# A change to a kernel

A Trainium2 kernel in raw Bass. Each change is traced through the code before it is run; then its result is given, and at the end why.

## The inputs

From the reference program:

~~~python
kernel_name = 'mk_gnn_preln_d2_gnn_r8_a7d9f8'
~~~

The reference program's inputs, by name, type and shape:

~~~text
x: float32 [12500, 32]
src: int32 [400000]
dst: int32 [400000]
edge_attr_16: float32 [400000, 16]
edge_weight: float32 [400000]
L0_gnn_W_bond: float32 [16, 1024]
L0_gnn_b_bond: float32 [1024]
L0_gnn_W_ih: float32 [96, 32]
L0_gnn_W_hh: float32 [96, 32]
L0_gnn_b_ih: float32 [96]
L0_gnn_b_hh: float32 [96]
~~~

## The kernel

This version passes the check below. Parts that the changes do not touch are left out, as marked.

~~~python
from contextlib import ExitStack
import concourse.bass as bass
from concourse import mybir
F32 = mybir.dt.float32
BF16 = mybir.dt.bfloat16
I32 = mybir.dt.int32
ALU = mybir.AluOpType
ACT = mybir.ActivationFunctionType
AX = mybir.AxisListType
P = 128
STEPS = 4
CH = 4
NQ = 4
QP = P // NQ
CPT = QP // CH
# ... lines 16 to 18 left out
J3 = P // CPT
GI = 4
GB = 7
# ... lines 22 to 24 left out
K1 = 17
def up(a, b):
    return -(-a // b) * b
class Chain:
    def __init__(self, engine, sem, base=0):
        self.engine, self.sem, self.base, self.n = engine, sem, base, 0
    def __call__(self, instruction):
        instruction.then_inc(self.sem, 1)
        self.n += 1
        self.engine.wait_ge(self.sem, self.base + self.n)
# ... lines 35 to 48 left out
def gnn_program(nc, x, src, dst, attr, weight, w_bond, b_bond, w_ih, w_hh, b_ih, b_hh, out):
    N, D = x.shape
# ... lines 51 to 54 left out
    HG = up(HB, GB)
    NG = HG // GB
# ... lines 57 to 60 left out
    T3 = up(-(-(E + N * (CH - 1)) // P), 2 * GI * J3)
    IT3 = T3 // J3
    QS = T3 * QP
# ... lines 64 to 67 left out
    NT = J3 * CPT
    NGR = IT3 // GI
    GW = GI * NT
# ... lines 71 to 79 left out
    with outer:
        def sem(name):
            return outer.enter_context(nc.semaphore(name))
# ... lines 83 to 120 left out
        with ExitStack() as sort:
# ... lines 122 to 127 left out
            def onehots(eng, out, key, width):
                n = out.shape[1]
                return eng.tensor_tensor(out, iota_b[:, 0:width].unsqueeze(1).broadcast_to([P, n, width]),
                                         key.unsqueeze(2).broadcast_to([P, n, width]), ALU.is_equal)
# ... lines 132 to 144 left out
            with ExitStack() as c1:
# ... lines 146 to 187 left out
                def _(dve):
                    ch = Chain(dve, s_cv, steps_v[0])
# ... lines 190 to 215 left out
                    def build(it, b, i):
                        dve.wait_ge(s_cnt, it + 1)
                        st_ = Chain(dve, s_cv, it * 3 + base)
# ... lines 219 to 230 left out
                def _(act):
                    act.wait_ge(s_split, 2)
                    def build(it, b, i):
# ... lines 234 to 237 left out
                        for u in range(J1):
                            last = act.activation(dist[:, u, :], iota_b[:], ACT.Abs, bias=neg[b][:, u:u + 1], scale=1.0)
                        last.then_inc(s_dist, 1)
# ... lines 241 to 244 left out
                def _(pe):
# ... lines 246 to 249 left out
                    def count(it, b, i):
                        pe.wait_ge(s_oh_v, it + 1)
                        pe.wait_ge(s_oh_a, it + 1)
                        for u in range(J1):
                            pe.matmul(pnode_s[:, 0:HB], oh_s[b][:, u, :], oh_hs[b][:, u, :], start=False, stop=False, skip_group_check=True)
                            last = pe.matmul(pnode_d[:, 0:HB], oh_d[b][:, u, :], oh_hd[b][:, u, :], start=False, stop=False, skip_group_check=True)
                        last.then_inc(s_cnt, 1)
# ... lines 257 to 263 left out
            with ExitStack() as c2:
# ... lines 265 to 284 left out
                def _(dve):
                    ch = Chain(dve, s_cv, steps_v[0])
                    one = ones_f[:, 0:1].broadcast_to([P, HB])
# ... lines 288 to 296 left out
                    ch(dve.tensor_tensor_scan(starts[:], one, t1[:], 0.0, ALU.mult, ALU.add))
# ... lines 298 to 300 left out
                    ch(dve.tensor_scalar(starts[:], starts[:], float(P), None, ALU.mult))
# ... lines 302 to 319 left out
                    ch(dve.tensor_tensor_scan(first[:], one, colsum[:], 0.0, ALU.mult, ALU.add))
# ... lines 321 to 323 left out
                    ch(dve.tensor_scalar(slots[:], first[:], float(CH), None, ALU.mult))
# ... lines 325 to 331 left out
                    for q in range(NQ - 1):
                        sp_ = spans[:, q, 0:HB]
                        ch(dve.scalar_tensor_tensor(out=sp_, in0=t1[:], scalar=float(QC * (q + 1)), in1=has_edges[:, 0:HB],
                                                    op0=ALU.is_ge, op1=ALU.mult))
                        ch(dve.scalar_tensor_tensor(out=sp_, in0=first[:], scalar=float(QC * (q + 1)), in1=sp_,
                                                    op0=ALU.is_lt, op1=ALU.mult))
                    ch(dve.tensor_scalar(t1[:], has_edges[:, 0:HB], -float(BIG), float(BIG), ALU.mult, ALU.add))
# ... lines 339 to 371 left out
            with ExitStack() as c3:
# ... lines 373 to 403 left out
                LS = QP.bit_length() - 1
                L3 = J3.bit_length() - 1
# ... lines 406 to 498 left out
                def _(dve):
                    KP = 18
                    AHEAD = 3
                    c0 = Chain(dve, s_v3)
                    c0(dve.memset(row[0][:, :, W_ONE], 1.0))
                    c0(dve.memset(row[1][:, :, W_ONE], 1.0))
                    for u in range(J1):
                        c0(dve.tensor_scalar(row_of[:, u, :], part_f[0:2 * J1, 0:1].broadcast_to([2 * J1, P]), float(u), float(P),
                                             ALU.is_equal, ALU.mult))
                        c0(dve.scalar_tensor_tensor(out=row_of[:, u, :], in0=part_f[0:2 * J1, 0:1].broadcast_to([2 * J1, P]),
# ... lines 509 to 514 left out
                    def take_keys(it, b):
# ... lines 516 to 520 left out
                        dve.scalar_tensor_tensor(out=key_f[b][:, 2, :], in0=key_f[b][:, 1, :], scalar=float(P), in1=key_f[b][:, 0, :],
                                                 op0=ALU.mult, op1=ALU.add).then_inc(s_kv, 1)
# ... lines 523 to 526 left out
                    def place_r3_a(ch, b):
# ... lines 528 to 532 left out
                        ch(dve.scalar_tensor_tensor(out=si[:], in0=quarter[:], scalar=-float(QS), in1=slot[:],
                                                    op0=ALU.mult, op1=ALU.add))
                    def place_r3_b(ch, b):
                        ch(dve.tensor_scalar(ti[:], si[:], LS, J3 - 1, ALU.logical_shift_right, ALU.bitwise_and))
                        ch(dve.tensor_copy(slot[:], ti[:]))
                        ch(dve.scalar_tensor_tensor(out=quarter[:], in0=quarter[:], scalar=float(QP * J3), in1=slot[:],
                                                    op0=ALU.mult, op1=ALU.add))
                    def place_r3_c(ch, b):
                        ch(dve.tensor_scalar(ti[:], si[:], QP - 1, L3, ALU.bitwise_and, ALU.logical_shift_left))
# ... lines 542 to 566 left out
                    def body(it, b, i, first):
                        ch = Chain(dve, s_v3, (it - 1) * KP + base) if not first else None
                        for u in range(J1):
                            t, k = it * J1 + u, ring(b, u)
                            dve.wait_ge(s_bx, t + 1)
                            dve.tensor_tensor_reduce(out=junk[:], in0=nextb[:, 0:HB], in1=o_bd[b][:, u, :], scale=1.0, scalar=0.0,
                                                     op0=ALU.mult, op1=ALU.add, accum_out=bpos[b][:, u:u + 1]).then_inc(s_bxr, 1)
                            dve.wait_ge(s_same, t + 1)
                            dve.scalar_tensor_tensor(out=psame[k][:, 0:P], in0=psame[k][:, 0:P], scalar=key_f[b][:, 2, u:u + 1],
                                                     in1=after_b[:], op0=ALU.is_equal, op1=ALU.mult,
# ... lines 577 to 584 left out
                            dve.tensor_tensor_reduce(out=plook[k][:, 0:HB], in0=plook[k][:, 0:HB], in1=o_hi[b][:, u, :],
                                                     scale=1.0, scalar=0.0, op0=ALU.mult, op1=ALU.add,
# ... lines 587 to 591 left out
                    last = IT1 - 1
                    ch = Chain(dve, s_v3, last * KP + base)
                    for n in range(len(stages)):
                        place_stage(n, ch, last, last % 2, last // 2)
# ... lines 596 to 614 left out
        with lay:
            sb, _ = alloc(lay)
            cat = sb("agg_h_one", [P, HG, 2 * D + 2])
            wb = sb("w_bond_blocks", [P, K1, P])
            wx = sb("w_gru", [2 * D + 2, 4 * D])
            mask4 = sb("chunk_of_row", [P, CPT])
# ... lines 621 to 631 left out
            def norm_relu(dve, ch, xin, xout, tmp):
                ch(dve.tensor_reduce(mean[:], xin, AX.X, ALU.add))
                ch(dve.tensor_scalar(mean[:], mean[:], 1.0 / D, None, ALU.mult))
                ch(dve.tensor_tensor(tmp, xin, mean[:].unsqueeze(2).broadcast_to([P, HG, D]), ALU.subtract))
                ch(dve.tensor_tensor(xout, tmp, tmp, ALU.mult))
                ch(dve.tensor_reduce(var[:], xout, AX.X, ALU.add))
                ch(dve.tensor_scalar(var[:], var[:], 1.0 / D, EPS, ALU.mult, ALU.add))
# ... lines 639 to 642 left out
                ch(dve.tensor_tensor(tmp, tmp, mean[:].unsqueeze(2).broadcast_to([P, HG, D]), ALU.mult))
# ... lines 644 to 646 left out
            with ExitStack() as c6:
                sb, pb = alloc(c6)
                wl = sb("w_bond_rows", [P, K1, D])
                wlt = sb("w_bond_cols", [P, K1, D])
# ... lines 651 to 656 left out
                block = c6.enter_context(nc.Block())
                @block.sync
                def _(sp):
                    sp.wait_ge(s_xz, 1)
                    n = 1
                    sp.dma_start(xs[:, 0:FULL, :], node_rows(x, FULL * P)).then_inc(s_x, 16)
                    if REST:
                        sp.dma_start(xs[0:REST, FULL, :], x[FULL * P:N, :]).then_inc(s_x, 16)
                        n = 2
                    sp.wait_ge(s_wz, 1)
                    for q in range(NQ):
                        rows = wl[q * D:(q + 1) * D]
                        sp.dma_start(rows[:, 0:KA, :], w_bond.rearrange("k (i j) -> i k j", j=D)).then_inc(s_w, 16)
                        sp.dma_start(rows[:, KA, :], b_bond.rearrange("(i j) -> i j", j=D)).then_inc(s_w, 16)
                    sp.dma_start(wg[0:D], w_ih.rearrange("(b g) j -> g b j", g=D)).then_inc(s_w, 16)
                    sp.dma_start(wg[D:2 * D], w_hh.rearrange("(b g) j -> g b j", g=D)).then_inc(s_w, 16)
                    sp.dma_start(wx[2 * D:2 * D + 1, 0:3 * D], b_ih.rearrange("(a g) -> a g", a=1)).then_inc(s_w, 16)
                    sp.dma_start(wx[2 * D + 1:2 * D + 2, 0:2 * D], b_hh[0:2 * D].rearrange("(a g) -> a g", a=1)).then_inc(s_w, 16)
                    sp.dma_start(wx[2 * D + 1:2 * D + 2, 3 * D:4 * D], b_hh[2 * D:3 * D].rearrange("(a g) -> a g", a=1)).then_inc(s_w, 16)
                    sp.wait_ge(s_xz, 2)
                    sp.dma_start(node_rows(ht, HG * P), cat[:, :, D:2 * D]).then_inc(s_h0, 16)
                    sp.wait_ge(s_h0, 16)
                @block.scalar
                def _(act):
                    act.wait_ge(s_sq, 1)
                    act.sqrt(var[:], var[:]).then_inc(s_sqd, 1)
                @block.vector
                def _(dve):
                    ch = Chain(dve, s_cv, steps_v[0])
                    ch(dve.memset(xs[:, FULL:HG, :], 0.0)) if FULL < HG else None
                    dve.sem_inc(s_xz, 1)
                    ch(dve.memset(wx[:], 0.0))
                    dve.sem_inc(s_wz, 1)
                    ch(dve.memset(wb[:], 0.0))
                    ch(dve.memset(cat[:], 1.0))
                    ch(dve.tensor_copy(pni[:], part_f[:]))
                    ch(dve.tensor_scalar(pni[:], pni[:], QP - 1, CH.bit_length() - 1, ALU.bitwise_and, ALU.logical_shift_right))
                    ch(dve.tensor_copy(pn[:], pni[:]))
                    ch(dve.tensor_scalar(mask4[:], iota1_f[:, 0:CPT], -1.0, pn[:, 0:1], ALU.add, ALU.is_equal))
                    dve.wait_ge(s_x, 16 * (2 if REST else 1))
                    norm_relu(dve, ch, xs[:], cat[:, :, D:2 * D], tmp[:])
                    dve.sem_inc(s_xz, 1)
                    dve.wait_ge(s_w, 16 * (2 * NQ + 5))
                    ch(dve.transpose(wlt[:].rearrange("p k j -> p (k j)"), wl[:].rearrange("p k j -> p (k j)")))
                    for q in range(NQ):
                        a = q * D
                        ch(dve.tensor_copy(wb[a:a + D, :, a:a + D], wlt[a:a + D]))
                    ch(dve.transpose(wgt[:].rearrange("p k j -> p (k j)"), wg[:].rearrange("p k j -> p (k j)")))
                    ch(dve.tensor_copy(wx[0:D, 0:3 * D], wgt[0:D].rearrange("p k j -> p (k j)")))
                    ch(dve.tensor_copy(wx[D:2 * D, 0:2 * D], wgt[D:2 * D, 0:2].rearrange("p k j -> p (k j)")))
                    ch(dve.tensor_copy(wx[D:2 * D, 3 * D:4 * D], wgt[D:2 * D, 2]))
                    steps_v[0] += ch.n
            s_rec = [sem(f"rec3_loaded{j}") for j in range(GI)]
            s_hg = [sem(f"h_gathered{j}") for j in range(GI)]
            s_fl = [sem(f"carry_flags_loaded{b}") for b in range(2)]
            s_a = sem("a_made")
            s_hb = sem("h_spread")
            s_t = sem("outer_in_psum")
            s_ts = sem("outer_copied")
            s_msg = sem("messages")
            s_scan = sem("scanned")
            s_tr = sem("scan_transposed")
            s_sc = sem("scan_copied")
            s_st = [sem(f"scan_stored{b}") for b in range(2)]
            s_cr = sem("carries_loaded")
            s_g = [sem(f"sums_gathered{g}") for g in range(NG)]
            s_agg = sem("aggregated")
            s_catt = sem("cat_transposed")
            s_ct = sem("cat_t_copied")
            s_gate = sem("gates_in_psum")
            s_sig = sem("sigmoid_done")
            s_pre = sem("pre_tanh")
            s_tanh = sem("tanh_done")
            s_new = sem("h_new")
            s_hw = sem("h_stored")
            s_v6 = sem("step_chain")
            rows3 = r3.rearrange("(i p u) w -> i p (u w)", p=P, u=J3)
            st_rows = st.rearrange("(q i c) d -> i c q d", q=NQ, c=NT)
            flag_rows = flags.rearrange("(q g c) w -> g (w q) c", q=NQ, c=GW)
            GPB = 2
            NB = J3 // GPB
            RING = 4
            KC = K1 * CPT
            with ExitStack() as c7:
                sb, pb = alloc(c7)
                rec = [sb(f"rec3_{j}", [P, J3, W3]) for j in range(GI)]
                hb = [sb(f"h_rows{j}", [P, J3, D]) for j in range(GI)]
                hq = [sb(f"h_by_quarter{b}", [P, J3, NQ, D]) for b in range(2)]
                am = [sb(f"a_masked{b}", [P, J3, K1, CPT]) for b in range(2)]
                ts = [sb(f"outer_sums{b}", [P, K1, GW]) for b in range(2)]
                fl = [sb(f"carry_flags{b}", [P, GW]) for b in range(2)]
                sc = [sb(f"scan{b}", [P, GW]) for b in range(2)]
                sct = [sb(f"scan_t{b}", [P, GI, P]) for b in range(2)]
                cr = sb("carries", [P, NQ - 1, D])
                crt = sb("carry_tmp", [P, GB, D])
                ct = sb("cat_t", [2 * D + 2, GB, P])
                rz = sb("rz", [P, GB, 2 * D])
                tn = sb("tn", [P, GB, D])
                tw = sb("tw", [P, GB, D])
                sums = ts[0][:].rearrange("p k c -> p (k c)")[:, 0:HG * D].rearrange("p (h d) -> p h d", d=D)
                pt = [pb(f"outer{k}", [P, 512]) for k in range(RING)]
# ... lines 758 to 763 stand in the diff
                        body(s)
                def groups_of_step(eng, s, body):
                    body(s * IT3, s * NGR, 0, 0, 0, True)
                    body(s * IT3 + GI, s * NGR + 1, 1, 0, 1, False)
                    with eng.Fori(1, NGR // 2) as i:
                        body(s * IT3 + i * (2 * GI), s * NGR + i * 2, 0, i, i * 2, False)
                        body(s * IT3 + i * (2 * GI) + GI, s * NGR + i * 2 + 1, 1, i, i * 2 + 1, False)
                @block.sync
                def _(sp):
                    def step(s):
                        def group(n0, ng, b, i, g, first):
                            for j in range(GI):
                                sp.wait_ge(s_a, n0 + j + 1)
                                sp.wait_ge(s_hb, n0 + j + 1)
                                sp.dma_start(rec[j][:], rows3[bass.ds(g * GI + j, 1)].rearrange("a p w -> (a p) w")).then_inc(s_rec[j], 16)
                            sp.wait_ge(s_scan, ng + 1)
                            sp.dma_start(fl[b][:], flag_rows[bass.ds(g, 1)].rearrange("a q c -> (a q) c")
                                         .unsqueeze(1).broadcast_to([NQ, QP, GW])).then_inc(s_fl[b], 16)
                        groups_of_step(sp, s, group)
                        for b in range(2):
                            sp.wait_ge(s_st[b], s * (32 * NGR) + 32 * NGR)
                        for q in range(NQ - 1):
                            sp.dma_start(cr[:, q, :], st[QC * (q + 1) - 1:QC * (q + 1), :].broadcast_to([P, D])).then_inc(s_cr, 16)
                        for g in range(NG):
                            sp.wait_ge(s_new, s * NG + g + 1)
                            sp.dma_start(ht[g * GB * P:(g + 1) * GB * P].rearrange("(h l) d -> l h d", l=P),
                                         cat[:, g * GB:(g + 1) * GB, D:2 * D]).then_inc(s_hw, 16)
                        sp.wait_ge(s_hw, s * (16 * NG) + 16 * NG)
                        hold(sp)
                    nsteps(sp, step)
                @block.gpsimd
                def _(pool):
                    def step(s):
                        pool.wait_ge(s_hw, s * (16 * NG))
                        hold(pool)
                        def group(n0, ng, b, i, g, first):
                            for j in range(GI):
                                pool.wait_ge(s_rec[j], ng * 16 + 16)
                                pool.wait_ge(s_hb, n0 + j + 1)
                                hold(pool)
                                for u in range(J3):
                                    if u % (J3 // 2) == 0 and not (first and j < 2):
                                        pool.wait_ge(s_t, n0 * NB + (j * NB + NB + (NB // 2 if u else 0)))
                                        hold(pool)
                                    pool.indirect_dma_start(
                                        out=hb[j][:, u, :], out_offset=None, in_=ht,
                                        in_offset=bass.IndirectOffsetOnAxis(ap=rec[j][:, u, W_DST:W_DST + 1].bitcast(I32), axis=0)
                                    ).then_inc(s_hg[j], 16)
                        groups_of_step(pool, s, group)
                        for b in range(2):
                            pool.wait_ge(s_st[b], s * (32 * NGR) + 32 * NGR)
                        hold(pool)
                        for g in range(NG):
                            for h in range(g * GB, (g + 1) * GB):
                                pool.indirect_dma_start(
                                    out=sums[:, h, :], out_offset=None, in_=st,
                                    in_offset=bass.IndirectOffsetOnAxis(ap=last_chunk[:, h:h + 1], axis=0)).then_inc(s_g[g], 16)
                    nsteps(pool, step)
# ... lines 822 to 831 stand in the diff
                    def step(s):
                        def make_a(n, ng, j, b):
# ... lines 834 to 847 stand in the diff
                            dve.wait_ge(s_fl[b], uses * 16 + 16)
                            dve.wait_ge(s_scan, ng + 2)
                            dve.wait_ge(s_tr, ng + 1)
                            dve.tensor_tensor_scan(sc[b][:], fl[b][:], pm[:, 0:GW],
                                                   sc[1 - b][:, GW - 1:GW], ALU.mult, ALU.add).then_inc(s_scan, 1)
                        def group(n0, ng, b, i, g, first):
                            for j in range(GI):
                                if j + 1 < GI:
                                    make_a(n0 + j + 1, ng, j + 1, (j + 1) % 2)
                                spread_h(n0 + j, ng, j)
                                if j == 1 and not first:
                                    scan(ng - 1, 1 - b, s * (NGR // 2) + i + b - 1)
                            if b == 0:
                                make_a(n0 + GI, ng + 1, 0, 0)
                        make_a(s * IT3, s * NGR, 0, 0)
                        group(s * IT3, s * NGR, 0, 0, 0, True)
                        group(s * IT3 + GI, s * NGR + 1, 1, 0, 1, False)
                        with dve.Fori(1, NGR // 2) as i:
                            make_a(s * IT3 + i * (2 * GI), s * NGR + i * 2, 0, 0)
                            group(s * IT3 + i * (2 * GI), s * NGR + i * 2, 0, i, i * 2, False)
                            group(s * IT3 + i * (2 * GI) + GI, s * NGR + i * 2 + 1, 1, i, i * 2 + 1, False)
                        scan(s * NGR + NGR - 1, 1, s * (NGR // 2) + NGR // 2 - 1)
# ... lines 870 to 877 stand in the diff
                            agg = cat[:, c, 0:D]
                            ch(dve.tensor_tensor(agg, sums[:, c, :], has_edges[:, c].unsqueeze(2).broadcast_to([P, GB, D]), ALU.mult))
                            for q in range(NQ - 1):
                                ch(dve.tensor_tensor(crt[:], cr[:, q, :].unsqueeze(1).broadcast_to([P, GB, D]),
                                                     spans[:, q, c].unsqueeze(2).broadcast_to([P, GB, D]), ALU.mult))
                                add = dve.tensor_tensor(agg, agg, crt[:], ALU.add)
                                if q < NQ - 2:
                                    ch(add)
                                else:
                                    add.then_inc(s_agg, 1)
                                    dve.wait_ge(s_agg, s * NG + g + 1)
                        def update(g):
                            c = slice(g * GB, (g + 1) * GB)
                            h = cat[:, c, D:2 * D]
                            dve.wait_ge(s_sig, s * NG + g + 1)
                            ch(dve.tensor_tensor(tn[:], rz[:, :, 0:D], pg[:, 0:GB, 3 * D:4 * D], ALU.mult))
                            dve.tensor_tensor(tn[:], tn[:], pg[:, 0:GB, 2 * D:3 * D], ALU.add).then_inc(s_pre, 1)
                            dve.wait_ge(s_tanh, s * NG + g + 1)
                            ch(dve.tensor_tensor(tw[:], h, tn[:], ALU.subtract))
                            ch(dve.tensor_tensor(tw[:], tw[:], rz[:, :, D:2 * D], ALU.mult))
                            dve.tensor_tensor(h, tw[:], tn[:], ALU.add).then_inc(s_new, 1)
                            dve.wait_ge(s_new, s * NG + g + 1)
                        aggregate(0)
                        for g in range(NG):
                            if g + 1 < NG:
                                aggregate(g + 1)
                            update(g)
                        assert ch.n == (2 * (NQ - 1)) * NG + 3 * NG == K, (ch.n, K)
                    nsteps(dve, step)
                @block.tensor
                def _(pe):
                    pe.sem_inc(s_t, 2 * NB)
                    pe.sem_inc(s_msg, 2)
                    pe.sem_inc(s_tr, 2)
                    def step(s):
                        def weigh(ng, b, copied):
                            pe.wait_ge(s_ts, copied)
                            pe.wait_ge(s_scan, ng + 2)
                            for k in range(K1):
                                last = pe.matmul(pm[:, 0:GW], wb[:, k, :], ts[b][:, k, :], start=(k == 0), stop=(k == K1 - 1))
                            last.then_inc(s_msg, 1)
                        def turn_scan(ng, b):
                            pe.wait_ge(s_scan, ng + 3)
                            pe.wait_ge(s_sc, ng + 1)
                            hold(pe)
                            for t in range(GI):
                                last = pe.transpose(px[:, t, :], sc[b][:, t * NT:(t + 1) * NT], ident_f[:])
                            last.then_inc(s_tr, 1)
                        def group(n0, ng, b, i, g_, first):
                            for j in range(GI):
                                pe.wait_ge(s_a, n0 + (j + GI + 1))
                                pe.wait_ge(s_hb, n0 + (j + GI + 1))
                                for g in range(NB):
                                    if g == NB // 2 and j == 0 and not first:
                                        weigh(ng - 1, 1 - b, n0 * NB + RING)
                                    if g == NB // 2 and j == 2 and not first:
                                        turn_scan(ng - 1, 1 - b)
                                    pe.wait_ge(s_ts, n0 * NB + (j * NB + g + 1))
                                    for u in range(g * GPB, (g + 1) * GPB):
                                        at = (u - g * GPB) * KC
                                        last = pe.matmul(pt[g % RING][:, at:at + KC], hq[j % 2][:, u, :, :].rearrange("p q d -> p (q d)"),
                                                         am[j % 2][:, u, :, :].rearrange("p k c -> p (k c)"), start=True, stop=True)
                                    last.then_inc(s_t, 1)
                        groups_of_step(pe, s, group)
                        weigh(s * NGR + NGR - 1, 1, s * (IT3 * NB) + IT3 * NB + RING)
                        turn_scan(s * NGR + NGR - 1, 1)
                        for g in range(NG):
                            pe.wait_ge(s_agg, s * NG + g + 1)
                            pe.wait_ge(s_ct, s * NG + g)
                            for h in range(GB):
                                last = pe.transpose(pt[h // 4][0:2 * D + 2, (h % 4) * P:(h % 4 + 1) * P],
                                                    cat[:, g * GB + h, :], ident_f[:])
                            last.then_inc(s_catt, 1)
                            pe.wait_ge(s_ct, s * NG + g + 1)
                            pe.wait_ge(s_pre, s * NG + g)
                            for h in range(GB):
                                last = pe.matmul(pg[:, h, :], ct[:, h, :], wx[:], start=True, stop=True)
                            last.then_inc(s_gate, 1)
                    nsteps(pe, step)
                @block.scalar
                def _(act):
                    act.sem_inc(s_ts, RING)
                    act.sem_inc(s_sc, 1)
                    def step(s):
# ... lines 962 to 969 left out
                        def group(n0, ng, b, i, g_, first):
                            act.wait_ge(s_msg, ng + 1)
                            for j in range(GI):
                                for g in range(NB):
# ... lines 974 to 976 left out
                                    w = GPB * CPT
                                    at = j * NT + g * w
                                    act.copy(ts[b][:, :, at:at + w].rearrange("p k (u c) -> p u k c", c=CPT),
                                             pt[g % RING][:, 0:GPB * KC].rearrange("p (u k c) -> p u k c", u=GPB, k=K1)
# ... lines 981 to 983 left out
                        for g in range(NG):
                            act.wait_ge(s_catt, s * NG + g + 1)
                            act.wait_ge(s_gate, s * NG + g)
                            act.copy(ct[:, 0:4, :], pt[0][0:2 * D + 2, :].rearrange("p (h l) -> p h l", l=P))
                            act.copy(ct[:, 4:GB, :], pt[1][0:2 * D + 2, 0:(GB - 4) * P].rearrange("p (h l) -> p h l", l=P)).then_inc(s_ct, 1)
                            act.wait_ge(s_gate, s * NG + g + 1)
                            act.wait_ge(s_new, s * NG + g)
                            act.activation(rz[:], pg[:, 0:GB, 0:2 * D], ACT.Sigmoid).then_inc(s_sig, 1)
# ... lines 992 to 1014 left out
            gs_chunks = gs.rearrange("(i k u) d -> i k (u d)", k=NQ * CPT, u=J3)
            sb, _ = alloc(lay)
            xs = sb("x_then_x2", [P, HG, D])
            with ExitStack() as c8:
# ... lines 1019 to 1022 left out
                rec = [sb(f"rec7_{r}", [P, J3, W3]) for r in range(GI)]
                ge = [sb(f"g_of_rows{r}", [P, J3, D]) for r in range(GI)]
                ms = [sb(f"ms{r}", [P, J3, D + 1]) for r in range(GI)]
                ix = [sb(f"ix{r}", [P, J3], I32) for r in range(GI)]
                fx = [sb(f"fx{r}", [P, J3]) for r in range(GI)]
# ... lines 1028 to 1048 left out
                def _(sp):
# ... lines 1050 to 1054 left out
                    def spread(g, b, i):
# ... lines 1056 to 1060 left out
                        sp.dma_start(fl[b][:], flag_rows[bass.ds(g, 1)].rearrange("a q c -> (a q) c")
                                     .unsqueeze(1).broadcast_to([NQ, QP, GW])).then_inc(s_fl2[b], 16)
                    def rows(g, b, i):
                        for j in range(GI):
# ... lines 1065 to 1068 left out
                            sp.dma_start(ge[j][:].rearrange("p u d -> p (u d)"),
                                         gs_chunks[bass.ds(g * GI + j, 1)].rearrange("a k w -> (a k) w")
                                         .unsqueeze(1).broadcast_to([NQ * CPT, CH, J3 * D])).then_inc(s_ge[j], 16)
                    message_groups(sp, spread, rows)
                @block.vector
                def _(dve):
                    ch = Chain(dve, s_cv, steps_v[0])
# ... lines 1076 to 1090 left out
                    ch(dve.tensor_tensor(dis[:], dis[:], deg[:], ALU.mult))
                    ch(dve.tensor_tensor(gt[:], gt[:], dis[:].unsqueeze(2).broadcast_to([P, HG, D]), ALU.mult))
                    dve.sem_inc(s_g7, 1)
                    ch(dve.memset(sv[:], 0.0))
                    for q in range(NQ - 1):
                        ch(dve.tensor_tensor(tmp[:], gt[:], spans[:, q, :].unsqueeze(2).broadcast_to([P, HG, D]), ALU.mult))
# ... lines 1097 to 1103 left out
                    def spread(g, b, i):
# ... lines 1105 to 1108 left out
                        dve.tensor_tensor_scan(gsp[b][:], fl[b][:], pgt[:, 0:GW],
                                               gsp[1 - b][:, GW - 1:GW], ALU.mult, ALU.add).then_inc(s_gsc, 1)
                        dve.wait_ge(s_gsc, g + 3)
                        dve.tensor_copy(gpm[:].rearrange("p j (c u) -> p j u c", c=CPT),
                                        gsp[b][:].rearrange("p (j u c) -> p j u c", j=GI, c=CPT)).then_inc(s_gpm, 1)
                    def rows(g, b, i):
                        for j in range(GI):
                            n = g * GI + j
                            dve.wait_ge(s_rl[j], g * 16 + 16)
                            dve.wait_ge(s_ms[j], g * (16 * J3))
                            dve.tensor_scalar(fx[j][:], rec[j][:, :, W_ONE], -float(BIG), float(BIG), ALU.mult, ALU.add).then_inc(s_mm, 1)
# ... lines 1120 to 1122 left out
                            dve.tensor_tensor(ms[j][:, :, 0:D], ge[j][:],
                                              rec[j][:, :, W_WEIGHT:W_WEIGHT + 1].broadcast_to([P, J3, D]), ALU.mult).then_inc(s_mm, 1)
# ... lines 1125 to 1145 left out
                def _(pe):
# ... lines 1147 to 1150 left out
                    def spread(g, b, i):
# ... lines 1152 to 1154 left out
                        for j in range(GI):
                            last = pe.transpose(pgt[:, j * NT:(j + 1) * NT], gl[b][:, j, :], ident_f[:])
                        last.then_inc(s_gt, 1)
# ... lines 1158 to 1160 left out
                        for j in range(GI):
                            last = pe.transpose(pgb[:, j, :], gpm[:, j, :], ident_f[:])
                        last.then_inc(s_gtb, 1)
                    message_groups(pe, spread, lambda g, b, i: None)
                @block.gpsimd
                def _(pool):
# ... lines 1167 to 1171 left out
                    def rows(g, b, i):
                        for j in range(GI):
                            pool.wait_ge(s_mm, (g * GI + j) * MP + (MP * GI + MP))
                            hold(pool)
                            for u in range(J3):
# ... lines 1177 to 1181 left out
                    for j in range(GI):
                        pool.wait_ge(s_ms[j], 16 * J3 * NGR)
# ... lines 1184 to 1191 left out
            with ExitStack() as c9:
# ... lines 1193 to 1216 left out
                def _(dve):
                    dve.memset(zero[:], 0.0).then_inc(s_z8, 1)
                    def build(it, b, i):
                        dve.wait_ge(s_ldn[b], i * 16 + 16)
                        dve.wait_ge(s_sum, it + 1)
                        for u in range(J2):
                            last = dve.tensor_scalar(on[b][:, u, :], iota1_f[:], mr[b][:, u, D:D + 1], None, ALU.is_equal)
                        last.then_inc(s_on, 1)
                    pairs(dve, IT2, build)
                    dve.wait_ge(s_sum, IT2 + 2)
                    ch = Chain(dve, s_cv, steps_v[0])
                    ch(dve.tensor_tensor(y[:], acc[:, 0:HB * D].rearrange("p (h d) -> p h d", d=D),
                                         dis[:, 0:HB].unsqueeze(2).broadcast_to([P, HB, D]), ALU.mult))
                    dve.tensor_tensor(y[:], y[:], xs[:, 0:HB, :], ALU.add).then_inc(s_y, 1)
                @block.tensor
                def _(pe):
# ... lines 1233 to 1236 left out
                    def body(it, b, i):
                        regs = [hi_registers(pe, pack_d, it * G + g) for g in range(G)]
                        pe.wait_ge(s_on, it + 1)
                        for u in range(J2):
                            last = pe.matmul(acc[:, bass.ds(regs[u // 4][u % 4] * D, D)], on[b][:, u, :], mr[b][:, u, 0:D],
                                             start=False, stop=False, skip_group_check=True)
                        last.then_inc(s_sum, 1)
# ... lines 1244 to 1262 left out
~~~

## The check

Each version is built for the chip and then run in the instruction-level simulator with its race detector on. The run must end, and the outputs must be finite and agree with the reference within bounds. A version can fail by a data race, a semaphore race, a deadlock, NaN or inf, wrong values, a read of memory that it has not written, or a refusal by the build. The simulator fills memory that was never written with NaN and refuses most reads of bytes that still belong to an earlier tile.

## Change 1, to the kernel above

~~~diff
--- before.py
+++ after.py
@@ -758,6 +758,8 @@
                 pm = pb("msg_psum", [P, 512])
                 px = pb("scan_t_psum", [P, GI, P])
                 pg = pb("gates", [P, 8, P])
+                mask_ps = pg[:, GB, 0:CPT]
+                one_ps = pg[:, GB, CPT:CPT + 1]
                 block = c7.enter_context(nc.Block())
                 def nsteps(eng, body):
                     with eng.Fori(0, STEPS) as s:
@@ -822,10 +824,13 @@
                 @block.vector
                 def _(dve):
                     K = 2 * (NQ - 1) * NG + 3 * NG
+                    V0 = 6
                     dve.memset(hq[0][:], 0.0).then_inc(s_v6, 1)
                     dve.memset(hq[1][:], 0.0).then_inc(s_v6, 1)
                     dve.memset(sc[1][:], 0.0).then_inc(s_v6, 1)
-                    dve.wait_ge(s_v6, 3)
+                    dve.tensor_copy(mask_ps, mask4[:]).then_inc(s_v6, 1)
+                    dve.memset(one_ps, 1.0).then_inc(s_v6, 1)
+                    dve.wait_ge(s_v6, V0 - 1)
                     dve.sem_inc(s_a, GI)
                     dve.sem_inc(s_hb, GI)
                     dve.sem_inc(s_scan, 2)
@@ -834,14 +839,15 @@
                             dve.wait_ge(s_rec[j], ng * 16 + 16)
                             dve.wait_ge(s_t, n * NB + NB)
                             dve.tensor_tensor(am[b][:], rec[j][:, :, 0:K1].unsqueeze(3).broadcast_to([P, J3, K1, CPT]),
-                                              mask4[:].unsqueeze(1).unsqueeze(1).broadcast_to([P, J3, K1, CPT]),
+                                              mask_ps.unsqueeze(1).unsqueeze(1).broadcast_to([P, J3, K1, CPT]),
                                               ALU.mult).then_inc(s_a, 1)
                         def spread_h(n, ng, j):
                             dve.wait_ge(s_hg[j], ng * (16 * J3) + 16 * J3)
                             dve.wait_ge(s_t, n * NB + NB)
                             for q in range(NQ):
                                 k = slice(q * QP, (q + 1) * QP)
-                                last = dve.tensor_copy(hq[j % 2][k, :, q, :], hb[j][k, :, :])
+                                last = dve.tensor_tensor(hq[j % 2][k, :, q, :], hb[j][k, :, :],
+                                                         one_ps[k].unsqueeze(2).broadcast_to([QP, J3, D]), ALU.mult)
                             last.then_inc(s_hb, 1)
                         def scan(ng, b, uses):
                             dve.wait_ge(s_msg, ng + 3)
@@ -870,8 +876,8 @@
                         dve.wait_ge(s_tr, s * NGR + NGR + 2)
                         dve.memset(sc[1][:, GW - 1:GW], 0.0).then_inc(s_v6, 1)
                         dve.wait_ge(s_cr, s * (16 * (NQ - 1)) + 16 * (NQ - 1))
-                        ch = Chain(dve, s_v6, s * (K + 1) + 4)
-                        dve.wait_ge(s_v6, s * (K + 1) + 4)
+                        ch = Chain(dve, s_v6, s * (K + 1) + V0)
+                        dve.wait_ge(s_v6, s * (K + 1) + V0)
                         def aggregate(g):
                             c = slice(g * GB, (g + 1) * GB)
                             dve.wait_ge(s_g[g], s * (16 * GB) + 16 * GB)
~~~

### Trace

1. Hunks in order.
 - Hunk 1 names `mask_ps = pg[:, GB, 0:CPT]` and `one_ps = pg[:, GB, CPT:CPT + 1]`, two views of the PSUM tensor `pg`. No allocation is added.
 - Hunk 2 adds `V0 = 6`, a `tensor_copy` from `mask4` to `mask_ps` and a `memset` of `one_ps`, both incrementing `s_v6`. The wait goes from 3 to `V0 - 1`.
 - Hunk 3 makes `make_a` read `mask_ps` instead of `mask4`. It also turns the four copies of `spread_h` into multiplies by `one_ps[k]`.
 - Hunk 4 moves the base of the step chain and its wait from 4 to `V0`.

2. Place of the new bytes. `pg` is `[P, 8, P]`, which is 4096 bytes per partition at four bytes an element, or two banks. With `GB = 7`, row 7 starts at byte 3584, in the second bank. `CPT = QP // CH = 32 // 4 = 8`, so `mask_ps` is bytes 3584 to 3615 and `one_ps` is bytes 3616 to 3619. Both are inside the tensor. The other PSUM tensors are four of `pt`, one `pm` and one `px`, six banks in all. The total of eight is unchanged.

3. Does anything else write row 7? The gate matmul writes `pg[:, h, :]` for `h in range(GB)`, rows 0 to 6. The sigmoid reads `pg[:, 0:GB, 0:2 * D]`, and `update` reads `pg[:, 0:GB, ...]`. No printed line writes row 7 apart from the two new instructions.

4. Does `start=True` on rows 4 to 6 destroy row 7, which shares their bank? The Trainium skill's PSUM page says such a matmul clears only the written-bits over the bank. Bytes it does not write keep their data and stay readable by VectorE. No accumulating matmul ever goes to row 7, so its cleared bits are never consulted. The mask and the one therefore survive from step 0 to step 3.

5. Legality of the two writes. They are VectorE writes to PSUM, where the element must be four bytes wide. `sb("chunk_of_row", [P, CPT])` and `pb("gates", [P, 8, P])` give no dtype. Other `sb` calls add `I32` only for integers, and `pg` receives fp32 matmul results and is read as such, so the default reads as fp32. The `alloc` body is left out. Row 7 starts on a four-byte multiple.

6. Legality of the reads. A VectorE instruction may take one tensor input from PSUM. In `make_a`, `in0` is `rec[j]` in SBUF and `in1` is `mask_ps`, so there is one. In `spread_h`, `hb[j]` is SBUF and `one_ps[k]` is PSUM, again one. GpSimd and DMA never touch these views.

7. Shapes.
 - `mask_ps` `[128, 8]`, unsqueezed twice at dim 1, is `[128, 1, 1, 8]`. It broadcasts to `[128, 16, 17, 8]`, since `J3 = 128 // 8 = 16` and `K1 = 17`. That is three free dimensions, as for `am[b]`.
 - `one_ps[k]` is `[32, 1]`; `unsqueeze(2)` makes `[32, 1, 1]`, which broadcasts to `[32, 16, D]`. The destination `hq[j % 2][k, :, q, :]` is `[32, 16, D]` and the source `hb[j][k, :, :]` is the same.
 - Slicing a view again already happens in `rows = wl[...]` followed by `rows[:, 0:KA, :]`.

8. Partitions. For q = 0..3, input, PSUM operand and output start together at 0, 32, 64 or 96. With only one SBUF tensor input, the two-quadrant hang condition cannot apply. Only the fourth multiply increments `s_hb`. Does it cover the first three? From q = 1 on, each one starts in a different quadrant from its predecessor's output, so by the VectorE page it is held until the earlier Vector instructions finish. The increment on q = 3 thus follows the other three writes.

9. First write before first read. The initial increments of `s_v6` are three SBUF memsets, the copy and the memset of `one_ps`, five in total. `dve.wait_ge(s_v6, V0 - 1)` waits for 5. Only afterwards does DVE do `sem_inc(s_a, GI)` and enter `step`, so the first `make_a(s * IT3, ...)` reads finished bytes. `mask4` was made in the earlier block through `ch(...)`, which waits on completion, and it lives in `lay`, as the old reads required.

10. Semaphore arithmetic in the steps. In step 0 the `memset(sc[1][:, GW - 1:GW], ...)` takes `s_v6` from 5 to 6, and the wait is `0 * (K + 1) + 6`. The chain then adds K by the assertion, reaching K + 6. In step 1 the memset gives K + 7, and the wait is `(K + 1) + 6 = K + 7`. In step 3 the memset gives `3K + 9`, and the wait is `3(K + 1) + 6 = 3K + 9`. The old code had 3 and 4 with the same difference. Every printed increment and wait of `s_v6` is on DVE.

11. Can a DVE read of row 7 meet a PE write into the same bank, a collision even at different addresses? Within a step, PE's `group` waits `s_a` to `n0 + (j + GI + 1)` and `s_hb` to the same count. At the last trip these cover every `make_a` and `spread_h` of the step, allowing for the initial `GI`. The gate matmuls come later in PE's stream, and also behind `s_agg`. All reads of row 7 in the step are complete before the first gate write.

12. The other direction: step s + 1's first `make_a` against step s's last gates. DVE ends step s with `update(NG - 1)`, which waits `s_sig >= s * NG + NG`. ACT's sigmoid for that group waits `s_gate >= s * NG + g + 1`, and `s_gate` is incremented by the last gate matmul of the group. Matmuls complete in order. DVE therefore passes after the PE write and after the ACT read of the bank.

13. ACT against DVE in that bank. ACT's printed copies during the groups read `pt`, and its only printed access to `pg` is the sigmoid, closed by `s_sig`. Lines 962 to 969, 974 to 976, 981 to 983 and 992 to 1014 are left out. The tanh is driven by `s_pre`, after DVE writes the SBUF tile `tn`, and nothing printed has it use `pg`.

14. The start of the block. The initial writes to row 7 precede the first gate matmul, because that matmul needs `s_agg` from a later DVE instruction past the wait of 5. PE's first work writes `pt`, a different bank.

15. Cycles and values. The diff adds no wait on another engine, so no new edge between queues appears. Multiplying fp32 `hb` by 1.0 leaves the values unchanged, and the mask holds the same 0 or 1. `hq` blocks off the diagonal remain at their initial zero.

16. Weighing. The riskiest new access is the read of `mask_ps` in the gate bank at the top of the next step. It is closed by `dve.wait_ge(s_sig, s * NG + g + 1)` behind `s_gate`, while the data survives because matmul starts clear only bits. The count base is consistent through all four steps. The forecast is a pass, with a small remainder for the omitted allocator and ACT lines.

Verdict before the run: it passes the check (chance of passing: 90 in 100).

### Result

The version passed the check. It also gave the right result on a Trainium2 chip.

## Why change 1 passed

A near version failed with a data race:

~~~text
PsumBankConflict: PSUM bank conflict (core 0): Activation READ(outer3) and the earlier DVE READ(outer3) both use PSUM bank 3, partitions 0-31, and nothing orders them: the earlier instruction is DVE instruction #25802 and engine Activation is only synchronized with DVE instructions through #25801.
Prior Instruction I-5728 : DVE TensorTensor wait:S[outer_in_psum]>=R[DVE_tmp_5725] out=[dt.float32@a_masked0_set:[[2176, 128], [1, 2176]]] in=[dt.float32@rec3_2_set:[[336, 128], [21, 16], [1, 17], [0, 8]], dt.float32@outer3_set+272:[[512, 128], [0, 16], [0, 17], [1, 8]]] op=AluOpType.mult  update:S[a_made]++1
[cut]
~~~

From that version to this one:

~~~diff
--- before.py
+++ after.py
@@ -738,5 +738,4 @@
             RING = 4
             KC = K1 * CPT
-            MASK_AT = GPB * KC
             with ExitStack() as c7:
                 sb, pb = alloc(c7)
@@ -760,6 +759,6 @@
                 px = pb("scan_t_psum", [P, GI, P])
                 pg = pb("gates", [P, 8, P])
-                mask_ps = pt[RING - 1][:, MASK_AT:MASK_AT + CPT]
-                one_ps = pt[RING - 1][:, MASK_AT + CPT:MASK_AT + CPT + 1]
+                mask_ps = pg[:, GB, 0:CPT]
+                one_ps = pg[:, GB, CPT:CPT + 1]
                 block = c7.enter_context(nc.Block())
                 def nsteps(eng, body):
~~~

The mask and the one now sit in a PSUM bank shared with other data, so the risk is another engine touching that bank while `make_a` or `spread_h` reads it. By the PSUM skill page, two engines on the same bank and quadrant at once collide, reads against reads included, whatever the address.

Row 7 of `pg` shares its bank with gate rows 4 to 6. PE writes gates only after `s_agg`, and its groups have already waited on `s_a` and `s_hb`, so that step's mask reads are over. ACT's sigmoid waits on `s_gate`. DVE cannot start the next step's `make_a` before `update` passes `dve.wait_ge(s_sig, s * NG + g + 1)`. The data outlives `start=True`, because that clears bits, not bytes (same page).

The near version put both views in `pt[RING - 1]`, the mask from column `MASK_AT` = 2 × 17 × 8 = 272 and the one at column 280. The message prints that `outer3` read at +272, by a DVE multiply into `a_masked0`. ACT drains `pt[g % RING]` during the same groups, beside DVE's `make_a` for later rows, and the message says nothing orders the two reads. The ACT instruction itself is cut off; it is likely the `act.copy` out of `pt[g % RING]`. Moving the views to `pg` puts them where ACT's printed read comes only after the groups.

The trace in hindsight. The forecast was right. Steps 11 to 13 decided it: they put PE's gate writes after the step's mask reads, and the next mask reads after the sigmoid. Step 4 closed the survival of the data. Step 5 rested on the left-out `alloc` body for the dtype; the near version's message prints `dt.float32` for `outer3` and `rec3_2`, which supports that default, and the build's acceptance agrees. Step 13 left the unprinted ACT lines open; the simulator pass shows no conflict there in the run made. The separate chip run gave the right result.

To carry over. When a constant is moved into spare columns of a PSUM bank, check every engine's access to that whole bank, reads included, against each read of the constant, across the step boundary too.
